# A change to a kernel

A Trainium2 kernel in raw Bass. Each change is traced through the code before it is run; then its result is given, and at the end why.

## The inputs

From the reference program:

~~~python
kernel_name = 'mk_xattn_ffn_d1_seqx_r2_e8ff2b'
~~~

The reference program's inputs, by name, type and shape:

~~~text
x: float32 [2, 2048, 512]
ctx_768: float32 [2, 77, 384]
L0_xattn_Wq: float32 [512, 1024]
L0_xattn_Wk: float32 [384, 1024]
L0_xattn_Wv: float32 [384, 1024]
L0_xattn_Wout: float32 [1024, 512]
L0_xattn_bout: float32 [512]
L0_ffn_W_r: float32 [512, 512]
L0_ffn_W_k: float32 [512, 512]
L0_ffn_W_v: float32 [512, 512]
L0_ffn_mu_r: float32 [512]
L0_ffn_mu_k: float32 [512]
~~~

## The kernel

This version passes the check below. Parts that the changes do not touch are left out, as marked.

~~~python
from contextlib import ExitStack
import concourse.bass as bass
from concourse import mybir
F32 = mybir.dt.float32
F32R = mybir.dt.float32r
ALU = mybir.AluOpType
ACT = mybir.ActivationFunctionType
X = mybir.AxisListType.X
P = 128
Q = 32
HEADS = 8
STRETCH = 1.5
EPS = 1e-5
BANK = 512
def xattn_ffn(nc, x, ctx_768, Wq, Wk, Wv, Wout, bout, W_r, W_k, W_v, mu_r, mu_k, out):
    batches, seq, D = x.shape
    C = ctx_768.shape[2]
    J = ctx_768.shape[0] * ctx_768.shape[1]
# ... lines 19 to 21 left out
    DC = D // P
    CC = C // P
    TILES = batches * seq // P
# ... lines 25 to 35 left out
    REST = QK - FULL * Q
    BLOCKS = FULL + 2
    WIDE = BLOCKS * Q
    HIGH1, ONE1 = QK, QK + REST
    HIGH2, ONE2 = ONE1 + 1, ONE1 + 1 + REST
    assert Q < 2 * REST + 1 < 2 * Q and ONE2 < WIDE and FULL == 9
    HIGH_ROWS = ONE1 + 1 - (FULL + 1) * Q
    SPLIT = J // Q
    FIRST = J - SPLIT * Q
    assert 0 < FIRST < Q and Q - REST < REST
# ... lines 46 to 51 left out
    x_dram = nc.dram_tensor("x_rows", (TILES * P, D), F32, kind="Internal").ap()
    p_dram = nc.dram_tensor("prob_rows", (TILES * P, 4 * WIDE), F32, kind="Internal").ap()
    x2_dram = nc.dram_tensor("x2_rows", (TILES * P, D), F32, kind="Internal").ap()
    with ExitStack() as stack:
        base = -(-nc.sbuf_base // 64) * 64
        cursor = [base]
        def size_of(shape):
            n = 4
            for s in shape[1:]:
                n *= s
            return -(-n // 32) * 32
        def sb(name, shape, dt=F32, at=None):
            offset = cursor[0] if at is None else at
            if at is None:
                cursor[0] += size_of(shape)
            assert offset + size_of(shape) <= nc.sbuf_top, (name, offset, size_of(shape), nc.sbuf_top)
            return nc.alloc_sbuf_tensor_at(name, shape, dt, offset=offset)
        A_hi = sb("A_hi", [P, DC, HJ], F32R)
        A_lo = sb("A_lo", [P, DC, HJ], F32R)
        at_B = cursor[0]
        B_hi = sb("B_hi", [P, FULL, D], F32R)
# ... lines 73 to 81 stand in the diff
        handed = sb("handed", [P, D])
        xT_hi = sb("xT_hi", [P, DC, P], F32R)
        at_xT = cursor[0]
        xT = sb("xT", [P, DC, P])
        xT_lo = sb("xT_lo", [P, DC, P], F32R, at=at_xT)
        probs = sb("probs", [P, 4, WIDE])
        probs_high = probs[:].bitcast(F32R)
        at_probs_handed = cursor[0]
        probs_handed = sb("probs_handed", [P, 4, WIDE])
        at_pT = cursor[0]
        pT_hi = sb("pT_hi", [P, BLOCKS, P], F32R)
        at_pT_rows = cursor[0]
        pT = sb("pT", [P, BLOCKS, P])
        pT_lo = sb("pT_lo", [P, FULL, P], F32R, at=at_pT_rows)
        at_x2 = cursor[0]
        x2 = [sb(f"x2_{i}", [P, D]) for i in range(4)]
        at_mix = cursor[0]
        mixed, mixed_hi, mixed_lo = {}, {}, {}
        for w in "kr":
            at_mixed = cursor[0]
            mixed[w] = sb(f"x{w}", [P, DC, 2 * P])
            mixed_lo[w] = sb(f"x{w}_lo", [P, DC, 2 * P], F32R, at=at_mixed)
            mixed_hi[w] = sb(f"x{w}_hi", [P, DC, 2 * P], F32R)
        at_act = cursor[0]
        act = sb("act", [P, DC, 2 * P])
        act_lo = sb("act_lo", [P, DC, 2 * P], F32R, at=at_act)
        act_hi = sb("act_hi", [P, DC, 2 * P], F32R)
        at_gate = cursor[0]
        gate = [sb(f"gate{i}", [P, D]) for i in range(2)]
        delta = [sb(f"delta{i}", [P, DC, P], at=at_gate + i * size_of([P, D])) for i in range(2)]
        at_xn2T = cursor[0]
        xn2T = sb("xn2T", [P, DC, 2 * P + 1])
        identity = sb("identity", [P, P])
        mu = {"k": sb("mu_k_cols", [P, DC]), "r": sb("mu_r_cols", [P, DC])}
# ... lines 116 to 129 left out
        neg_max = sb("neg_max", [P, HEADS])
        row_sum = sb("row_sum", [P, HEADS])
        inv_sum = sb("inv_sum", [P, HEADS])
        ctx_sum = sb("ctx_sum", [P, CC])
        ctx_shift = sb("ctx_shift", [P, CC])
# ... lines 135 to 142 stand in the diff
        at += size_of([P, HEADS, J])
        ctx0 = sb("ctx0", [P, C], at=at)
        at += size_of([P, C])
        ctx1 = sb("ctx1", [J - P, C], at=at)
        at += size_of([P, C])
        wk = sb("wk", [P, CC, inner], at=at)
        at += size_of([P, CC, inner])
        wv = sb("wv", [P, CC, inner], at=at)
        assert at + size_of([P, CC, inner]) <= at_ffn_weights
        vT = sb("vT", [P, HEADS, J], at=at_pT)
        picked = sb("picked", [P, 4, 4, Q], at=at_pT_rows)
        bias_rows = sb("bias_rows", [P, D], at=at_pT_rows + size_of([P, 4, 4, Q]))
        x_early = sb("x_early", [P, D], at=at_x2 + 3 * size_of([P, D]))
        wout = sb("wout", [P, HEADS, D], at=at_mix)
# ... lines 157 to 162 stand in the diff
        def bank(name):
            return stack.enter_context(nc.psum_tensor(name, [P, BANK], F32))
        S = [bank(f"scores{i}") for i in range(3)]
        T = [bank(f"ffn{i}") for i in range(3)]
        O = bank("attended")
        XB = bank("spare")
        def sem(name):
            return stack.enter_context(nc.semaphore(name))
# ... lines 171 to 173 left out
        wv_loaded, wout_loaded, mu_loaded = sem("wv_loaded"), sem("wout_loaded"), sem("mu_loaded")
        ffn_loaded = {w: sem(f"ffn_{w}_loaded") for w in "krv"}
# ... lines 176 to 185 left out
        A_done, A_hi_ready, A_ready = sem("A_done"), sem("A_hi_ready"), sem("A_ready")
        values_done, vT_ready = sem("values_done"), sem("vT_ready")
        picked_cleared, picked_ready, bias_cleared, bias_loaded = (
            sem("picked_cleared"), sem("picked_ready"), sem("bias_cleared"), sem("bias_loaded"))
        B_done, B_hi_ready, B_ready = sem("B_done"), sem("B_hi_ready"), sem("B_ready")
        packed_rows_ready, packed_hi_ready, packed_lo_ready, packed_part_ready, packed_ready = (
# ... lines 192 to 197 stand in the diff
        xn_stored, xn_handed = sem("xn_stored"), sem("xn_handed")
        x_turned, xT_hi_ready, xT_ready = sem("x_turned"), sem("xT_hi_ready"), sem("xT_ready")
        scores_done = sem("scores_done")
        max_ready, exp_done, inv_ready = sem("max_ready"), sem("exp_done"), sem("inv_ready")
        normalised_early, normalised_late, high_ready, probs_ready = (
# ... lines 203 to 211 left out
        mixed_ready = {w: sem(f"x{w}_ready") for w in "kr"}
        mixed_hi_ready = {w: sem(f"x{w}_hi_ready") for w in "kr"}
        mixed_split = {w: sem(f"x{w}_split") for w in "kr"}
# ... lines 215 to 221 left out
        def begun(n):
            return not isinstance(n, int) or n >= 0
        def is_tile(t):
            return not isinstance(t, int) or 0 <= t < TILES
        def is_pair(q):
            return not isinstance(q, int) or 0 <= q < PAIRS
        def turned_by_pe(t):
            return isinstance(t, int) and t < 2
        def is_last(t):
            return isinstance(t, int) and t == TILES - 1
# ... lines 232 to 243 left out
        def x_view(rows):
            return rows[:].rearrange("p (c k) -> p c k", k=P)
        def in_quarters(rows):
            return rows[:].rearrange("p (c q i) -> p c q i", q=4, i=Q)
        def by_quarter(rows):
            return rows[:].rearrange("p (q c i) -> p c q i", q=4, i=Q)
        def head_columns(h):
            return h // 2, slice((h % 2) * J, (h % 2 + 1) * J)
        WQ_BANKS = T + [XB]
        A_BANKS = [S, T]
        V_BANKS = [XB, T[0], T[1]]
        B_BANKS = [T[2], XB, T[0], T[1]]
        LAST_BANKS = [T[2], S[1]]
        W_BANKS = [T[2], XB, T[0], T[1]]
        block = stack.enter_context(nc.Block())
        @block.sync
        def _(sp):
            wk_rows = Wk.rearrange("(c p) n -> p c n", p=P)
            wq_rows = Wq.rearrange("(c p) n -> p c n", p=P)
            def load_rows(dst, src, loaded):
                sp.dma_start(dst[:], src.rearrange("(c p) n -> p c n", p=P)).then_inc(loaded, 16)
            sp.dma_start(ctx0[:], ctx_rows[0:P, :]).then_inc(ctx_loaded, 16)
            sp.dma_start(ctx1[:], ctx_rows[P:J, :]).then_inc(ctx_loaded, 16)
            for b, (h0, h1) in enumerate(HEAD_BANKS):
                sp.dma_start(wk[:, :, h0 * P:h1 * P], wk_rows[:, :, h0 * P:h1 * P]).then_inc(wk_loaded[b], 16)
                if b == 0:
                    sp.dma_start(x_in[0][:], xt[0:P, :]).then_inc(x_loaded[0], 16)
            for i in range(4):
                cols = slice(2 * i * P, 2 * (i + 1) * P)
                sp.dma_start(wq[:, :, cols], wq_rows[:, :, cols]).then_inc(wq_loaded[i], 16)
            sp.dma_start(x_in[1][:], xt[P:2 * P, :]).then_inc(x_loaded[1], 16)
            load_rows(wv, Wv, wv_loaded)
# ... lines 276 to 288 stand in the diff
                for row in (ONE1 % Q, ONE2 % Q):
                    sp.dma_start(bias_rows[row:row + 1, :], bias).then_inc(bias_loaded, 16)
            def store_x(t):
                sp.wait_ge(xn_ready, t + 1)
                sp.dma_start(x_dram[bass.ds(t * P, P), :], normed[:]).then_inc(xn_stored, 16)
            def hand(dram, t, landed):
                rows = dram[bass.ds(t * P, P), :].rearrange("(r i) (q k) -> q i r k", i=Q, q=4)
                for q in range(4):
                    sp.dma_start(handed[q * Q:(q + 1) * Q, :].rearrange("i (r k) -> i r k", r=4), rows[q]
                                 ).then_inc(landed, 16)
            def hand_x(t):
                sp.wait_ge(xn_stored, 16 * (t - 1))
                if begun(t - 5):
                    sp.wait_ge(xn2T_ready, t - 3)
                elif begun(t - 3):
                    sp.wait_ge(x_turned, t)
                hand(x_dram, t, xn_handed)
            def store_probs(t):
                sp.wait_ge(probs_ready, t + 1)
                sp.dma_start(p_dram[bass.ds(t * P, P), :], probs[:].rearrange("p q k -> p (q k)")
                             ).then_inc(probs_stored, 16)
            def hand_probs(t):
                sp.wait_ge(probs_stored, 16 * (t + 1))
                if begun(t - 1):
                    sp.wait_ge(probs_turned, t)
                rows = p_dram[bass.ds(t * P, P), :].rearrange("(r i) (q k) -> q i r k", i=Q, q=4)
                for q in range(4):
                    sp.dma_start(probs_handed[q * Q:(q + 1) * Q, :, :], rows[q]).then_inc(probs_landed, 16)
            def store_x2(t):
                sp.wait_ge(xn2_ready, t + 1)
                sp.dma_start(x2_dram[bass.ds(t * P, P), :], normed2[:]).then_inc(xn2_stored, 16)
            def hand_x2(t):
                sp.wait_ge(xn2_stored, 16 * (t + 1))
                if not begun(t - 1):
                    sp.wait_ge(x_turned, 5)
                elif begun(t - 2) and is_tile(t + 3):
                    sp.wait_ge(x_turned, t + 4)
                else:
                    sp.wait_ge(xn2T_ready, t)
                hand(x2_dram, t, xn2_handed)
            def load_x(t, slot):
                sp.wait_ge(x2_ready, t - 3)
                sp.dma_start(x_in[slot][:], xt[bass.ds(t * P, P), :]).then_inc(x_loaded[slot], 16)
            def store(q, j, slot):
                sp.wait_ge(out_ready, 2 * q + j + 1)
                sp.dma_start(yt[bass.ds((2 * q + j) * P, P), :], x2[slot][:]).then_inc(stored[slot], 16)
            def store_last():
                rows = yt[(TILES - 1) * P:TILES * P, :]
                for i in range(2):
                    cols = slice(i * D // 2, (i + 1) * D // 2)
                    sp.wait_ge(last_ready, i + 1)
                    sp.dma_start(rows[:, cols], x2[3][:, cols]).then_inc(stored[3], 16)
# ... lines 341 to 362 left out
            sp.wait_ge(consts_ready, 1)
# ... lines 364 to 381 left out
            turns(sp, step)
            store(PAIRS - 1, 0, 2)
            store_last()
            for i in range(4):
                sp.wait_ge(stored[i], 16 * (GROUPS + i // 3))
        @block.tensor
        def _(te):
            def three_passes(psum, left, right, first, last):
                te.matmul(psum, left[0], right[0], start=first, stop=False)
                te.matmul(psum, left[0], right[1], start=False, stop=False)
                return te.matmul(psum, left[1], right[0], start=False, stop=last)
            def turn_x(t):
                te.wait_ge(xn_ready, t + 1)
                if begun(t - 1):
                    te.wait_ge(xT_ready, t)
                rows = normed2 if t else normed
                for c in range(DC):
                    last = te.transpose(O[:, c * P:(c + 1) * P], rows[:, c * P:(c + 1) * P], identity[:])
# ... lines 400 to 411 stand in the diff
                if begun(t - 1):
                    te.wait_ge(x2_ready, t)
                for g, (c0, c1) in enumerate(P_GROUPS):
                    te.wait_ge(pT_ready, 3 * t + g + 1)
                    for c in range(c0, min(c1, FULL)):
                        if isinstance(t, int) and t == 0:
                            te.wait_ge(B_ready, c + 1)
                        three_passes(O[:], (pT_hi[:, c, :], pT_lo[:, c, :]), (B_hi[:, c, :], B_lo[:, c, :]),
                                     c == 0, False)
                if isinstance(t, int) and t == 0:
                    te.wait_ge(packed_ready, 2)
                te.matmul(O[:], pT_hi[:, FULL, :], B_packed[:, 0, :], start=False, stop=False)
                last = te.matmul(O[:], pT_hi[:, FULL + 1, :], B_packed[:, 1, :], start=False, stop=True)
                last.then_inc(attended, 1)
            def ffn_rows(bank, parts, j, weights, ready=None):
                for c in range(DC):
                    if ready and c % 2 == 0:
                        te.wait_ge(ready[0], ready[1] + c // 2)
                    rows = tuple(p[:, c, j * P:(j + 1) * P] for p in parts)
                    last = three_passes(bank[:], rows, tuple(w[:, c, :] for w in weights), c == 0, c == DC - 1)
                return last
            def gate_rows(q, j):
# ... lines 434 to 440 stand in the diff
                te.wait_ge(mixed_split["k"], 2 * q + 2)
                for j in range(2):
                    if begun(q - 1):
                        te.wait_ge(gated, 2 * q + j - 1)
                    for m in (2 * j, 2 * j + 1):
                        for c in range(DC):
                            cols = tuple(w[:, c, m * P:(m + 1) * P] for w in WT["k"])
                            last = three_passes(T[1 + j][:, (m % 2) * 2 * P:(m % 2 + 1) * 2 * P], cols,
# ... lines 449 to 451 left out
            def value_rows(q, j):
                te.wait_ge(square_ready, 2 * q + j + 1)
                ffn_rows(T[1 + j], (act_hi, act_lo), j, WT["v"], (act_split, 2 * q + 1)).then_inc(kv_done, 1)
            def turn_last_x2():
                te.wait_ge(xn2_ready, TILES)
                te.wait_ge(exp_done, 3 * TILES)
                for c in range(DC):
                    last = te.transpose(S[0][:, c * P:(c + 1) * P], normed2[:, c * P:(c + 1) * P], identity[:])
                last.then_inc(last_turned, 1)
            def last_value_rows():
                rows = tuple(a[:, :, P:2 * P] for a in (act_hi, act_lo))
                te.wait_ge(square_ready, 2 * PAIRS)
                for i, bank in enumerate(LAST_BANKS):
                    cols = slice(i * D // 2, (i + 1) * D // 2)
                    for c in range(DC):
                        last = three_passes(bank[:, 0:D // 2], tuple(r[:, c, :] for r in rows),
                                            tuple(w[:, c, cols] for w in WT["v"]), c == 0, c == DC - 1)
# ... lines 469 to 489 stand in the diff
                    scores(t + 2)
                if is_tile(t):
                    attend(t)
                if is_pair(q) and half == 0:
                    gate_rows(q, 0)
                    key_columns(q)
                if is_pair(q) and half == 1:
                    gate_rows(q, 1)
                    value_rows(q, 0)
                    if is_last(t):
# ... lines 500 to 504 left out
            def values_out(c):
                bank = B_BANKS[c % len(B_BANKS)]
# ... lines 507 to 509 left out
                for q in range(4):
# ... lines 511 to 513 left out
                    elif c < FULL:
                        at = c * Q - (h % 2) * J
                        cols = vT[:, h, at:at + Q]
                    else:
                        cols = picked[:, q, 2 + c - FULL, :]
                    rows = bank[q * Q:(q + 1) * Q, :]
                    last = te.matmul(rows, cols, wout[:, 2 * q if c == SPLIT else h, :], start=True, stop=c != SPLIT)
                if c == SPLIT:
                    for q in range(4):
                        last = te.matmul(bank[q * Q:(q + 1) * Q, :], picked[:, q, 1, :], wout[:, 2 * q + 1, :],
# ... lines 524 to 538 left out
            for b, (h0, h1) in enumerate(HEAD_BANKS):
                te.wait_ge(wk_loaded[b], 16)
                for h in range(h0, h1):
                    for c in range(CC):
                        last = te.matmul(S[b][:, (h - h0) * J:(h - h0 + 1) * J], wk[:, c, h * P:(h + 1) * P],
                                         ctxT_keys[:, c, :], start=(c == 0), stop=(c == CC - 1))
                last.then_inc(keys_done, 1)
            for h in range(HEADS):
# ... lines 547 to 552 left out
                for c in range(DC):
                    last = te.transpose(WQ_BANKS[h % len(WQ_BANKS)][:, c * P:(c + 1) * P],
                                        wq[:, c, h * P:(h + 1) * P], identity[:])
                last.then_inc(wq_turned, 1)
            turn_x(0)
            for c in range(DC):
                if c >= 2:
                    te.wait_ge(A_ready, 3 * (c - 1))
                for b, (h0, h1) in enumerate(HEAD_BANKS):
# ... lines 562 to 571 left out
                    last.then_inc(A_done, 1)
            te.wait_ge(wv_loaded, 16)
            te.wait_ge(ctxT_ready, 1)
            for b, (h0, h1) in enumerate(HEAD_BANKS):
                if b:
                    te.wait_ge(A_ready, 3 * (DC - 1) + b)
                for h in range(h0, h1):
                    for c in range(CC):
# ... lines 580 to 599 stand in the diff
        @block.scalar
        def _(act_e):
            copy = nc.scalar.copy
            def x_norm(t, slot):
                act_e.wait_ge(shift1_ready, t + 1)
                if begun(t - 3):
                    act_e.wait_ge(xn_stored, 16 * (t - 2))
                elif begun(t - 2):
                    act_e.wait_ge(x_turned, 1)
                to = x_view((normed, normed2)[t]) if turned_by_pe(t) else by_quarter(normed)
                rows = x_in[slot] if slot is not None else x_early
                rows = x_view(rows) if turned_by_pe(t) else in_quarters(rows)
                nc.scalar.activation(to, rows, ACT.Identity, bias=shift1[:], scale=rstd1[:]).then_inc(xn_ready, 1)
            def x2_norm(t, slot):
                act_e.wait_ge(shift2_ready, t + 1)
                if begun(t - 1):
# ... lines 616 to 629 stand in the diff
                    if begun(t - 1):
                        act_e.wait_ge(probs_stored, 16 * t)
                act_e.wait_ge(max_ready, 3 * t + b + 1)
                for h in range(h0, h1):
                    q, cols = head_columns(h)
                    last = nc.scalar.activation(probs[:, q, cols], S[b][:, (h - h0) * J:(h - h0 + 1) * J],
                                                ACT.Exp, bias=neg_max[:, h:h + 1], accum_out=row_sum[:, h:h + 1])
                last.then_inc(exp_done, 1)
            def normalise_early(t):
                act_e.wait_ge(inv_ready, 2 * t + 1)
                for h in range(EARLY):
                    q, cols = head_columns(h)
                    last = nc.scalar.mul(probs[:, q, cols], probs[:, q, cols], inv_sum[:, h:h + 1])
                last.then_inc(normalised_early, 1)
            def pack_hi(t):
                act_e.wait_ge(normalised_early, t + 1)
                act_e.wait_ge(normalised_late, t + 1)
                rest = probs[:, :, FULL * Q:QK]
                copy(probs_high[:, :, HIGH1:HIGH1 + REST], rest)
                copy(probs_high[:, :, HIGH2:HIGH2 + REST], rest).then_inc(high_ready, 1)
            def probs_hi(t, g):
                c0, c1 = P_GROUPS[g]
                if g == 0:
                    act_e.wait_ge(probs_turned, t + 1)
                    if begun(t - 1):
                        act_e.wait_ge(attended, t)
                copy(pT_hi[:, c0:c1, :], pT[:, c0:c1, :]).then_inc(pT_hi_ready, 1)
            def mixed_high(w, t, half):
                cols = slice(half * P, (half + 1) * P)
                act_e.wait_ge(mixed_ready[w], t + 1)
                copy(mixed_hi[w][:, :, cols], mixed[w][:, :, cols]).then_inc(mixed_hi_ready[w], 1)
            def squares_hi(q):
                if begun(q - 1):
                    act_e.wait_ge(kv_done, 2 * q)
                for j in range(2):
                    act_e.wait_ge(square_ready, 2 * q + j + 1)
                    copy(act_hi[:, 2 * j:2 * j + 2, :], act[:, 2 * j:2 * j + 2, :]).then_inc(act_hi_ready, 1)
            def squares(q, j):
                if j == 0 and begun(q - 1):
                    act_e.wait_ge(kv_done, 2 * q)
                act_e.wait_ge(k_done, 2 * q + j + 1)
                a = act[:, 2 * j:2 * j + 2, :]
                nc.scalar.activation(a, T[1 + j][:].rearrange("p (c k) -> p c k", k=2 * P), ACT.Relu
                                     ).then_inc(relu_ready, 1)
                act_e.wait_ge(relu_ready, 2 * q + j + 1)
                nc.scalar.activation(a, a, ACT.Square).then_inc(square_ready, 1)
            def open_gate(q, half, t):
                act_e.wait_ge(r_done, 2 * q + half + 1)
                if is_tile(t - 1) and not is_last(t - 1):
                    act_e.wait_ge(mixed_ready["r"], t)
# ... lines 680 to 692 stand in the diff
                if c < FULL:
                    copy(B_hi[:, c, :], bank[:]).then_inc(B_hi_ready, 1)
                else:
                    copy(B_packed[:, 0, :], bank[:]).then_inc(packed_ready, 1)
            def packed_values_hi():
                act_e.wait_ge(packed_rows_ready, 1)
                copy(packed_high[:], packed_rows[:]).then_inc(packed_hi_ready, 1)
            def step(g, s):
# ... lines 701 to 706 left out
                if is_tile(t + 2):
                    for b in range(3):
                        exponentials(t + 2, b)
# ... lines 710 to 726 left out
            act_e.wait_ge(ctxT_keys_ready, 1)
            copy(ctxT[:], XB[:, 0:CC * J].rearrange("p (c j) -> p c j", j=J)).then_inc(ctxT_ready, 1)
            for b, (h0, h1) in enumerate(HEAD_BANKS):
                act_e.wait_ge(keys_done, b + 1)
                copy(kT[:, h0:h1, :], S[b][:, 0:(h1 - h0) * J].rearrange("p (h j) -> p h j", j=J)
                     ).then_inc(kT_ready, 1)
            x_norm(0, 0)
            for h in range(0, HEADS, 2):
                act_e.wait_ge(wq_turned, h + 1)
                copy(wqT[:, h, :], WQ_BANKS[h % len(WQ_BANKS)][:]).then_inc(wqT_even_ready, 1)
            for c in range(DC):
                for b, (h0, h1) in enumerate(HEAD_BANKS):
                    act_e.wait_ge(A_done, 3 * c + b + 1)
                    copy(A_hi[:, c, h0 * J:h1 * J], A_BANKS[c % 2][b][:, 0:(h1 - h0) * J]).then_inc(A_hi_ready, 1)
                if c == 0:
                    x_hi(0)
                if c == 1:
                    x_norm(1, 1)
            x_norm(2, 2)
            for b, (h0, h1) in enumerate(HEAD_BANKS):
# ... lines 747 to 762 stand in the diff
            values_hi(0)
            exponentials(1, 2)
            for c in range(1, 3):
                values_hi(c)
            x_hi(2)
# ... lines 768 to 780 left out
            for b in range(3):
                exponentials(2, b)
            x_hi(3)
            normalise_early(2)
            pack_hi(2)
# ... lines 786 to 793 stand in the diff
            normalise_early(3)
            pack_hi(3)
            x2_norm(1, 1)
            for i in range(3):
                probs_hi(2, i)
            mixed_high("k", 0, 0)
            mixed_high("r", 0, 0)
            turns(act_e, step)
        @block.vector
        def _(dve):
            v = nc.vector
            def low_part(dst, value, hi):
                return v.tensor_tensor(dst, value, hi.bitcast(F32), ALU.subtract)
            def statistics(rows, raw, stats, raw_ready, stats_ready, t):
                v.bn_stats(raw[:], rows[:]).then_inc(raw_ready, 1)
# ... lines 809 to 811 left out
            def x_statistics(t, slot, loads):
                if slot is None:
                    dve.wait_ge(early_loaded, 16)
                else:
                    dve.wait_ge(x_loaded[slot], 16 * loads)
                if begun(t - 1):
                    dve.wait_ge(shift1_ready, t)
                statistics(x_in[slot] if slot is not None else x_early, raw1, stats1, raw1_ready, stats1_ready, t)
            def turn_blocks(dst, src, width):
                blocks = "p (r k i) -> p r k i"
                return v.transpose(dst.rearrange("p k (r i) -> p r k i", i=Q),
                                   src.rearrange(blocks, r=4, k=width, i=Q))
            def x_turn(t):
                dve.wait_ge(xn_handed, 64 * (t - 1))
                dve.wait_ge(scores_done, 3 * t)
# ... lines 827 to 833 stand in the diff
                if is_last(t):
                    dve.wait_ge(last_turned, 1)
                    v.tensor_copy(xn2T[:, :, 1 + half * P:1 + (half + 1) * P], x_view(S[0])).then_inc(xn2T_ready, 1)
                    return
                dve.wait_ge(xn2_handed, 64 * (t + 1))
                turn_blocks(xn2T[:, :, 1 + half * P:1 + (half + 1) * P], handed[:], DC).then_inc(xn2T_ready, 1)
            def probs_turn(t):
                dve.wait_ge(probs_landed, 64 * (t + 1))
                if begun(t - 1):
# ... lines 843 to 846 left out
            def probs_lo(t, g):
# ... lines 848 to 850 left out
                low_part(pT_lo[:, c0:c1, :], pT[:, c0:c1, :], pT_hi[:, c0:c1, :]).then_inc(pT_ready, 1)
            def maxima(t, b):
                h0, h1 = HEAD_BANKS[b]
                dve.wait_ge(scores_done, 3 * t + b + 1)
                v.tensor_reduce(neg_max[:, h0:h1], S[b][:, 0:(h1 - h0) * J].rearrange("p (h j) -> p h j", j=J),
                                X, ALU.max, negate=True).then_inc(max_ready, 1)
            def inverse_early(t):
                dve.wait_ge(exp_done, 3 * t + 2)
                if begun(t - 1):
                    dve.wait_ge(normalised_early, t)
                v.reciprocal(inv_sum[:, 0:EARLY], row_sum[:, 0:EARLY]).then_inc(inv_ready, 1)
            def normalise_late(t):
# ... lines 863 to 867 left out
                v.tensor_tensor(heads, heads, scale, ALU.mult).then_inc(normalised_late, 1)
            def pack_lo(t):
                dve.wait_ge(high_ready, t + 1)
                rest = probs[:, :, FULL * Q:QK]
                low_part(rest, rest, probs_high[:, :, HIGH1:HIGH1 + REST]).then_inc(probs_ready, 1)
            def add_x(t, g, slot):
                dve.wait_ge(attended, t + 1)
                if begun(t - 4):
                    dve.wait_ge(stored[slot], 16 * g)
                v.tensor_tensor(x2[slot][:], O[:], x_in[slot][:], ALU.add).then_inc(x2_ready, 1)
# ... lines 878 to 881 left out
            def mix(t, half, pair):
# ... lines 883 to 893 left out
                elif begun(t - 3):
                    dve.wait_ge(out_ready, t - 2)
                v.tensor_tensor(change, xn2T[:, :, cols], xn2T[:, :, before], ALU.subtract).then_inc(delta_ready, 1)
                dve.wait_ge(delta_ready, t + 1)
                for w in "kr":
                    if begun(pair - 1):
# ... lines 900 to 903 left out
                    for c in range(DC):
                        last = v.scalar_tensor_tensor(out=mixed[w][:, c, before], in0=change[:, c, :],
                                                      scalar=mu[w][:, c:c + 1], in1=xn2T[:, c, before],
                                                      op0=ALU.mult, op1=ALU.add)
                    last.then_inc(mixed_ready[w], 1)
            def mixed_low(w, t, half):
                cols = slice(half * P, (half + 1) * P)
                dve.wait_ge(mixed_hi_ready[w], t + 1)
                low_part(mixed_lo[w][:, :, cols], mixed[w][:, :, cols], mixed_hi[w][:, :, cols]
                         ).then_inc(mixed_split[w], 1)
            def squares_lo(q):
                for j in range(2):
                    dve.wait_ge(act_hi_ready, 2 * q + j + 1)
                    low_part(act_lo[:, 2 * j:2 * j + 2, :], act[:, 2 * j:2 * j + 2, :],
                             act_hi[:, 2 * j:2 * j + 2, :]).then_inc(act_split, 1)
            def open_values(q, j):
                dve.wait_ge(gate_ready, 2 * q + j + 1)
                dve.wait_ge(kv_done, 2 * q + j + 1)
                v.scalar_tensor_tensor(out=gate[j][:], in0=gate[j][:], scalar=1.0, in1=T[1 + j][:],
                                       op0=ALU.add, op1=ALU.mult).then_inc(gated, 1)
            def last_rows():
                dve.wait_ge(gate_ready, 2 * PAIRS)
                for i, bank in enumerate(LAST_BANKS):
                    cols = slice(i * D // 2, (i + 1) * D // 2)
                    dve.wait_ge(last_done, i + 1)
                    v.scalar_tensor_tensor(out=gate[1][:, cols], in0=gate[1][:, cols], scalar=1.0,
# ... lines 930 to 944 stand in the diff
            def pack_values():
                dve.wait_ge(bias_loaded, 32)
                dve.wait_ge(B_done, BLOCKS)
                v.tensor_tensor(packed_rows[:], B_BANKS[(FULL + 1) % len(B_BANKS)][:], bias_rows[:], ALU.add
                                ).then_inc(packed_rows_ready, 1)
            def pack_values_lo():
                dve.wait_ge(packed_hi_ready, 1)
                dve.wait_ge(rows_marked, 1)
                low_part(packed_part[:], packed_rows[:], packed_high[:]).then_inc(packed_lo_ready, 1)
                dve.wait_ge(packed_lo_ready, 1)
                v.tensor_scalar(packed_part[:], packed_part[:], low_rows[:], None, ALU.mult).then_inc(packed_part_ready, 1)
                dve.wait_ge(packed_part_ready, 1)
                v.scalar_tensor_tensor(out=B_packed[:, 1, :], in0=packed_high[:].bitcast(F32), scalar=high_rows[:],
                                       in1=packed_part[:], op0=ALU.mult, op1=ALU.add).then_inc(packed_ready, 1)
            def step(g, s):
                t, q, half = place(g, s)
                pair = q if half == 0 else q + 1
                if half == 0 and is_pair(q - 1) and not is_last(t - 1):
# ... lines 963 to 967 left out
                if is_tile(t + 2):
                    for b in range(3):
                        maxima(t + 2, b)
# ... lines 971 to 982 left out
                if is_last(t - 1):
                    open_values(q - 1, 1)
                if is_tile(t + 3):
                    x_lo(t + 3)
# ... lines 987 to 1000 left out
            v.tensor_scalar(ctx_shift[:], ctx_sum[:], (1.0 - STRETCH) * SCALE / J, None, ALU.mult
                            ).then_inc(ctx_shifted, 1)
            dve.wait_ge(ctx_shifted, 1)
            for c in range(CC):
                last = v.tensor_scalar(ctxT_keys[:, c, :], ctx_view[:, c, :], STRETCH * SCALE, ctx_shift[:, c:c + 1],
                                       ALU.mult, ALU.add)
# ... lines 1007 to 1012 left out
            for c in range(DC):
                for b, (h0, h1) in enumerate(HEAD_BANKS):
                    dve.wait_ge(A_hi_ready, 3 * c + b + 1)
                    low_part(A_lo[:, c, h0 * J:h1 * J], A_BANKS[c % 2][b][:, 0:(h1 - h0) * J],
                             A_hi[:, c, h0 * J:h1 * J]).then_inc(A_ready, 1)
# ... lines 1018 to 1034 stand in the diff
            values_lo(0)
            x_turn(2)
            inverse_early(1)
            values_lo(1)
            normalise_late(1)
            values_lo(2)
            x_lo(2)
# ... lines 1042 to 1051 left out
            for b in range(3):
                maxima(2, b)
            inverse_early(2)
            x_turn(3)
            normalise_late(2)
            x_lo(3)
            pack_lo(2)
            add_x(0, 0, 0)
# ... lines 1060 to 1067 stand in the diff
            x_turn(4)
            normalise_late(3)
            x_lo(4)
            pack_lo(3)
            add_x(1, 0, 1)
            x2_turn(0, 0, 0)
# ... lines 1074 to 1080 stand in the diff
            turns(dve, step)
            last_rows()
        @block.gpsimd
        def _(pool):
            gp = nc.gpsimd
            def inverse_root(stats, var, rstd, shift, stats_ready, var_ready, rstd_ready, shift_ready, norm_ready, n):
                pool.wait_ge(stats_ready, n + 1)
                if begun(n - 1):
                    pool.wait_ge(norm_ready, n)
                pool.nop(nofuse=True)
                gp.tensor_scalar(var[:], stats[:, 1:2], EPS, 1.0, ALU.add, ALU.mult).then_inc(var_ready, 1)
# ... lines 1092 to 1095 left out
                gp.tensor_scalar(shift[:], stats[:, 0:1], rstd[:], -1.0, ALU.mult, ALU.mult).then_inc(shift_ready, 1)
# ... lines 1097 to 1110 left out
            def output(q, j, slot):
                pool.wait_ge(gated, 2 * q + j + 1)
                gp.tensor_tensor(x2[slot][:], gate[j][:], x2[slot][:], ALU.add).then_inc(out_ready, 1)
            def pick_columns():
                pool.wait_ge(vT_ready, 3)
# ... lines 1116 to 1137 left out
            gp.memset(identity[:], 0.0).then_inc(identity_zeroed, 1)
# ... lines 1139 to 1152 left out
            gp.tensor_scalar(low_rows[:], high_rows[:], -1.0, 1.0, ALU.mult, ALU.add).then_inc(rows_marked, 1)
# ... lines 1154 to 1184 left out
~~~

## The check

Each version is built for the chip and then run in the instruction-level simulator with its race detector on. The run must end, and the outputs must be finite and agree with the reference within bounds. A version can fail by a data race, a semaphore race, a deadlock, NaN or inf, wrong values, a read of memory that it has not written, or a refusal by the build. The simulator fills memory that was never written with NaN and refuses most reads of bytes that still belong to an earlier tile.

## Change 1, to the kernel above

~~~diff
--- before.py
+++ after.py
@@ -73,9 +73,12 @@
         B_lo = sb("B_lo", [P, FULL, D], F32R)
         B_packed = sb("B_packed", [P, 2, D], F32R)
         at_ffn_weights = cursor[0]
-        WT = {}
+        WT, turned_w = {}, {}
         for w in ("k", "r", "v"):
-            WT[w] = (sb(f"W{w}T_hi", [P, DC, D], F32R), sb(f"W{w}T_lo", [P, DC, D], F32R))
+            hi, at_low = sb(f"W{w}T_hi", [P, DC, D], F32R), cursor[0]
+            WT[w] = (hi, sb(f"W{w}T_lo", [P, DC, D], F32R))
+            if w != "v":
+                turned_w[w] = sb(f"W{w}T", [P, DC, D], at=at_low)
         x_in = [sb(f"x_in{i}", [P, D]) for i in range(4)]
         normed = sb("normed", [P, D])
         normed2 = sb("normed2", [P, D])
@@ -135,8 +138,8 @@
         wq = sb("wq", [P, DC, inner], at=at_ffn_weights)
         wqT = sb("wqT", [P, HEADS, D], at=at_ffn_weights + size_of([P, DC, inner]))
         at_raw = at_ffn_weights + 2 * size_of([P, DC, inner])
-        raw_w = {"k": sb("raw_wk", [P, DC, D], at=at_raw),
-                 "r": sb("raw_wr", [P, DC, D], at=at_raw + size_of([P, DC, D])),
+        raw_w = {"k": sb("raw_wk", [P, 4 * DC, P], at=at_raw),
+                 "r": sb("raw_wr", [P, 4 * DC, P], at=at_raw + size_of([P, DC, D])),
                  "v": sb("raw_wv", [P, DC, D], at=at_act)}
         at = at_B
         kT = sb("kT", [P, HEADS, J], at=at)
@@ -157,6 +160,7 @@
         assert at_mix + size_of([P, HEADS, D]) <= at_act
         ctxT = sb("ctxT", [P, CC, J], at=at_probs_handed)
         ctxT_keys = sb("ctxT_keys", [P, CC, J], at=at_probs_handed + size_of([P, CC, J]))
+        x1T = (sb("x1T_hi", [P, DC, P], F32R, at=at_gate), sb("x1T_lo", [P, DC, P], F32R, at=at_gate + size_of([P, D])))
         packed_high = sb("packed_high", [P, D], F32R, at=at_gate)
         packed_part = sb("packed_part", [P, D], at=at_gate + size_of([P, D]))
         packed_rows = sb("packed_rows", [P, D], at=at_xn2T)
@@ -192,6 +196,7 @@
             sem("packed_rows_ready"), sem("packed_hi_ready"), sem("packed_lo_ready"), sem("packed_part_ready"),
             sem("packed_ready"))
         W_turned, W_hi_ready, W_ready = sem("W_turned"), sem("W_hi_ready"), sem("W_ready")
+        Wv_turned, Wv_hi_ready, Wv_ready = sem("Wv_turned"), sem("Wv_hi_ready"), sem("Wv_ready")
         raw1_ready, stats1_ready, var1_ready, rstd1_ready, shift1_ready, xn_ready = (
             sem("raw1_ready"), sem("stats1_ready"), sem("var1_ready"), sem("rstd1_ready"), sem("shift1_ready"),
             sem("xn_ready"))
@@ -276,13 +281,19 @@
             sp.dma_start(x_in[2][:], xt[2 * P:3 * P, :]).then_inc(x_loaded[2], 16)
             load_rows(wout, Wout, wout_loaded)
             sp.dma_start(x_in[3][:], xt[3 * P:4 * P, :]).then_inc(x_loaded[3], 16)
-            load_rows(raw_w["k"], W_k, ffn_loaded["k"])
-            load_rows(raw_w["r"], W_r, ffn_loaded["r"])
+            def load_quarters(w, src):
+                rows = src.rearrange("(b i) (q k) -> q i b k", i=Q, q=4)
+                for q in range(4):
+                    sp.dma_start(raw_w[w][q * Q:(q + 1) * Q, :, :], rows[q]).then_inc(ffn_loaded[w], 16)
+            load_quarters("k", W_k)
+            load_quarters("r", W_r)
             sp.dma_start(x_early[:], xt[4 * P:5 * P, :]).then_inc(early_loaded, 16)
             load_rows(raw_w["v"], W_v, ffn_loaded["v"])
             with nc.allow_non_contiguous_dma(reason="two vectors of 512 as columns"):
                 for w, src in (("k", mu_k), ("r", mu_r)):
-                    sp.dma_start(mu[w][:], src.rearrange("(c p) -> p c", p=P)).then_inc(mu_loaded, 16)
+                    for q in range(4):
+                        part = src[q * P:(q + 1) * P].rearrange("(k i) -> i k", i=Q)
+                        sp.dma_start(mu[w][q * Q:(q + 1) * Q, :], part).then_inc(mu_loaded, 16)
             def load_bias():
                 sp.wait_ge(bias_cleared, 1)
                 bias = bout.rearrange("(a d) -> a d", a=1)
@@ -400,12 +411,13 @@
                 last.then_inc(x_turned, 1)
             def scores(t):
                 te.wait_ge(xT_ready, t + 1)
+                hi, lo = x1T if isinstance(t, int) and t == 1 else (xT_hi, xT_lo)
                 for b, (h0, h1) in enumerate(HEAD_BANKS):
                     if begun(t - 1):
                         te.wait_ge(exp_done, 3 * t + b - 2)
                     n0, n1 = h0 * J, h1 * J
                     for c in range(DC):
-                        last = three_passes(S[b][:, 0:n1 - n0], (xT_hi[:, c, :], xT_lo[:, c, :]),
+                        last = three_passes(S[b][:, 0:n1 - n0], (hi[:, c, :], lo[:, c, :]),
                                             (A_hi[:, c, n0:n1], A_lo[:, c, n0:n1]), c == 0, c == DC - 1)
                     last.then_inc(scores_done, 1)
             def attend(t):
@@ -434,7 +446,8 @@
                 if begun(q - 1) or j:
                     te.wait_ge(gate_ready, 2 * q + j)
                 else:
-                    te.wait_ge(W_ready, 3 * DC)
+                    te.wait_ge(W_ready, 2 * DC)
+                    te.wait_ge(Wv_ready, DC)
                 te.wait_ge(mixed_split["r"], 2 * q + j + 1)
                 ffn_rows(T[0], (mixed_hi["r"], mixed_lo["r"]), j, WT["r"]).then_inc(r_done, 1)
             def key_columns(q):
@@ -469,21 +482,16 @@
                     last.then_inc(last_done, 1)
             def turn_weights(chunks):
                 for n in chunks:
-                    w, c = "krv"[n // DC], n % DC
-                    te.wait_ge(ffn_loaded[w], 16)
+                    te.wait_ge(ffn_loaded["v"], 16)
                     if n >= len(W_BANKS):
-                        te.wait_ge(W_ready, n - len(W_BANKS) + 1)
-                    elif n:
-                        te.wait_ge(vT_ready, n)
-                    else:
-                        te.wait_ge(A_ready, 3 * DC)
-                    if n == 2 * DC:
+                        te.wait_ge(Wv_ready, n - len(W_BANKS) + 1)
+                    if n == 0:
                         te.wait_ge(B_ready, FULL)
                         te.wait_ge(packed_ready, 2)
                     to = W_BANKS[n % len(W_BANKS)]
                     for m in range(DC):
-                        last = te.transpose(to[:, m * P:(m + 1) * P], raw_w[w][:, m, c * P:(c + 1) * P], identity[:])
-                    last.then_inc(W_turned, 1)
+                        last = te.transpose(to[:, m * P:(m + 1) * P], raw_w["v"][:, m, n * P:(n + 1) * P], identity[:])
+                    last.then_inc(Wv_turned, 1)
             def step(g, s):
                 t, q, half = place(g, s)
                 if is_tile(t + 2):
@@ -580,20 +588,18 @@
                         last = te.matmul(V_BANKS[b][:, (h - h0) * J:(h - h0 + 1) * J], wv[:, c, h * P:(h + 1) * P],
                                          ctxT[:, c, :], start=(c == 0), stop=(c == CC - 1))
                 last.then_inc(values_done, 1)
-            turn_weights(range(0, 4))
+            turn_x(1)
             te.wait_ge(A_ready, 3 * DC)
             scores(0)
-            turn_x(1)
-            turn_weights(range(4, 8))
             scores(1)
             te.wait_ge(wout_loaded, 16)
+            te.wait_ge(vT_ready, 3)
             te.wait_ge(picked_ready, 1)
-            te.wait_ge(W_ready, 8)
             for c in range(BLOCKS):
                 values_out(c)
             scores(2)
             attend(0)
-            turn_weights(range(8, 12))
+            turn_weights(range(0, 4))
             scores(3)
             attend(1)
             turns(te, step)
@@ -616,14 +622,14 @@
                     act_e.wait_ge(xn2_stored, 16 * t)
                 else:
                     act_e.wait_ge(x_turned, 2)
-                to = x_view(normed2) if is_last(t) else by_quarter(normed2)
-                rows = x_view(x2[slot]) if is_last(t) else in_quarters(x2[slot])
+                to = in_quarters(normed2) if is_last(t) else normed2[:]
+                rows = by_quarter(x2[slot]) if is_last(t) else x2[slot][:]
                 nc.scalar.activation(to, rows, ACT.Identity, bias=shift2[:], scale=rstd2[:]).then_inc(xn2_ready, 1)
             def x_hi(t):
                 act_e.wait_ge(x_turned, t + 1)
-                if begun(t - 1):
+                if begun(t - 2):
                     act_e.wait_ge(scores_done, 3 * t)
-                copy(xT_hi[:], x_view(O) if turned_by_pe(t) else xT[:]).then_inc(xT_hi_ready, 1)
+                copy((x1T[0] if isinstance(t, int) and t == 1 else xT_hi)[:], x_view(O) if turned_by_pe(t) else xT[:]).then_inc(xT_hi_ready, 1)
             def exponentials(t, b):
                 h0, h1 = HEAD_BANKS[b]
                 if b == 0:
@@ -680,13 +686,13 @@
                 else:
                     act_e.wait_ge(out_ready, 2 * q - 1 + half)
                 nc.scalar.activation(gate[half][:], T[0][:], ACT.Tanh, scale=0.5).then_inc(gate_ready, 1)
-            def weights_hi(n):
-                w, c = "krv"[n // DC], n % DC
-                act_e.wait_ge(W_turned, n + 1)
+            def weights_hi(w, c):
                 if w == "v":
-                    nc.scalar.mul(WT[w][0][:, c, :], W_BANKS[n % len(W_BANKS)][:], 0.5).then_inc(W_hi_ready, 1)
+                    act_e.wait_ge(Wv_turned, c + 1)
+                    nc.scalar.mul(WT[w][0][:, c, :], W_BANKS[c][:], 0.5).then_inc(Wv_hi_ready, 1)
                 else:
-                    copy(WT[w][0][:, c, :], W_BANKS[n % len(W_BANKS)][:]).then_inc(W_hi_ready, 1)
+                    act_e.wait_ge(W_turned, 4 * "kr".index(w) + 4)
+                    copy(WT[w][0][:, c, :], turned_w[w][:, c, :]).then_inc(W_hi_ready, 1)
             def values_hi(c):
                 act_e.wait_ge(B_done, c + 1)
                 bank = B_BANKS[c % len(B_BANKS)]
@@ -747,16 +753,15 @@
                 act_e.wait_ge(values_done, b + 1)
                 copy(vT[:, h0:h1, :], V_BANKS[b][:, 0:(h1 - h0) * J].rearrange("p (h j) -> p h j", j=J)
                      ).then_inc(vT_ready, 1)
-            for n in range(0, 4):
-                weights_hi(n)
-            exponentials(0, 0)
-            exponentials(0, 1)
             x_hi(1)
-            exponentials(0, 2)
-            for n in range(4, 8):
-                weights_hi(n)
+            for c in range(DC):
+                weights_hi("k", c)
+            for b in range(3):
+                exponentials(0, b)
             normalise_early(0)
             pack_hi(0)
+            for c in range(DC):
+                weights_hi("r", c)
             x_norm(3, 3)
             exponentials(1, 0)
             exponentials(1, 1)
@@ -786,8 +791,8 @@
             x2_norm(0, 0)
             for i in range(3):
                 probs_hi(1, i)
-            for n in range(8, 12):
-                weights_hi(n)
+            for c in range(DC):
+                weights_hi("v", c)
             for b in range(3):
                 exponentials(3, b)
             x_hi(4)
@@ -827,7 +832,8 @@
                 turn_blocks(xT[:], handed[:], DC).then_inc(x_turned, 1)
             def x_lo(t):
                 dve.wait_ge(xT_hi_ready, t + 1)
-                low_part(xT_lo[:], x_view(O) if turned_by_pe(t) else xT[:], xT_hi[:]).then_inc(xT_ready, 1)
+                hi, lo = x1T if isinstance(t, int) and t == 1 else (xT_hi, xT_lo)
+                low_part(lo[:], x_view(O) if turned_by_pe(t) else xT[:], hi[:]).then_inc(xT_ready, 1)
             def x2_turn(t, half, pair):
                 if half == 1 and begun(pair - 1):
                     dve.wait_ge(halo_kept, pair)
@@ -930,15 +936,21 @@
                                            in1=bank[:, 0:D // 2], op0=ALU.add, op1=ALU.mult).then_inc(last_gated, 1)
                     dve.wait_ge(last_gated, i + 1)
                     v.tensor_tensor(x2[3][:, cols], gate[1][:, cols], x2[3][:, cols], ALU.add).then_inc(last_ready, 1)
-            def weights_lo(n):
-                hi, lo = WT["krv"[n // DC]]
-                bank = W_BANKS[n % len(W_BANKS)]
-                dve.wait_ge(W_hi_ready, n + 1)
-                if n // DC == 2:
-                    v.scalar_tensor_tensor(out=lo[:, n % DC, :], in0=bank[:], scalar=0.5, in1=hi[:, n % DC, :].bitcast(F32),
-                                           op0=ALU.mult, op1=ALU.subtract).then_inc(W_ready, 1)
+            def weights_turn(w, blocks):
+                dve.wait_ge(ffn_loaded[w], 64)
+                to = turned_w[w][:].rearrange("p k (b r i) -> p b r k i", r=4, i=Q)
+                for b in blocks:
+                    rows = raw_w[w][:, 4 * b:4 * b + 4, :].rearrange("p r (k i) -> p r k i", i=Q)
+                    v.transpose(to[:, b], rows).then_inc(W_turned, 1)
+            def weights_lo(w, c):
+                hi, lo = WT[w][0][:, c, :], WT[w][1][:, c, :]
+                if w == "v":
+                    dve.wait_ge(Wv_hi_ready, c + 1)
+                    v.scalar_tensor_tensor(out=lo, in0=W_BANKS[c][:], scalar=0.5, in1=hi.bitcast(F32),
+                                           op0=ALU.mult, op1=ALU.subtract).then_inc(Wv_ready, 1)
                 else:
-                    low_part(lo[:, n % DC, :], bank[:], hi[:, n % DC, :]).then_inc(W_ready, 1)
+                    dve.wait_ge(W_hi_ready, DC * "kr".index(w) + c + 1)
+                    low_part(lo, turned_w[w][:, c, :], hi).then_inc(W_ready, 1)
             def values_lo(c):
                 dve.wait_ge(B_hi_ready, c + 1)
                 low_part(B_lo[:, c, :], B_BANKS[c % len(B_BANKS)][:], B_hi[:, c, :]).then_inc(B_ready, 1)
@@ -1018,17 +1030,22 @@
                 if c == 0:
                     x_lo(0)
             x_statistics(2, 2, 1)
-            for n in range(0, 4):
-                weights_lo(n)
+            weights_turn("k", range(0, 4))
+            x_lo(1)
+            for c in range(DC):
+                weights_lo("k", c)
             x_statistics(3, 3, 1)
-            for b in range(3):
-                maxima(0, b)
-            x_lo(1)
+            maxima(0, 0)
+            dve.wait_ge(A_done, 3 * DC)
+            weights_turn("r", range(0, 2))
+            maxima(0, 1)
+            weights_turn("r", range(2, 4))
+            maxima(0, 2)
             inverse_early(0)
-            for n in range(4, 8):
-                weights_lo(n)
             normalise_late(0)
             pack_lo(0)
+            for c in range(DC):
+                weights_lo("r", c)
             x_statistics(4, None, 1)
             for b in range(3):
                 maxima(1, b)
@@ -1060,8 +1077,8 @@
             probs_turn(1)
             for i in range(3):
                 probs_lo(1, i)
-            for n in range(8, 12):
-                weights_lo(n)
+            for c in range(DC):
+                weights_lo("v", c)
             for b in range(3):
                 maxima(3, b)
             inverse_early(3)
@@ -1074,7 +1091,7 @@
             probs_turn(2)
             for i in range(3):
                 probs_lo(2, i)
-            dve.wait_ge(mu_loaded, 32)
+            dve.wait_ge(mu_loaded, 128)
             mix(0, 0, 0)
             mixed_low("k", 0, 0)
             mixed_low("r", 0, 0)
~~~

### Trace

1. The diff, in order.
- `turned_w["k"/"r"]`: F32 [P, DC, D] at the bytes of `WkT_lo`, `WrT_lo`. `raw_wk`, `raw_wr` become [P, 16, P], same size.
- `x1T` hi/lo: 2048 bytes each at `at_gate`.
- Semaphores `Wv_turned`, `Wv_hi_ready`, `Wv_ready`.
- SP: W_k and W_r arrive as four quarter DMAs each (64 per semaphore); mu as four DMAs each (128 in all).
- PE: `scores(1)` reads `x1T`; `gate_rows` waits 2*DC and DC; only v is turned by PE; `turn_x(1)` moves ahead of `scores(0)`; `vT_ready` 3 replaces `W_ready` 8.
- ACT: `x2_norm` layouts; `x_hi` guard and target; `weights_hi(w, c)`; new order.
- DVE: `x_lo` target, `weights_turn`, `weights_lo(w, c)`, new order, `mu_loaded` 128.

2. Overlays. The bank-wide operands and the mu comment give D = 512, DC = 4; HEADS·P gives inner = 1024. `wq` takes 16384 bytes, exactly `WkT_hi`+`WkT_lo`; `wqT` takes `WrT_hi`+`WrT_lo`; `raw_wk` sits on `WvT_hi`, `raw_wr` on `WvT_lo`. In `hi, at_low = sb(...), cursor[0]` the cursor is read after hi is allocated, so `at_low` is where the lo tile goes.

3. Does `weights_turn("k")` overwrite `wq` while PE reads it? DVE has already passed `A_hi_ready` 12, hence `A_done` 12, and PE issued all the `wq` transposes before those matmuls. PE matmuls complete in program order by the Trainium skill's TensorE page. Closed.

4. Does `weights_turn("r")` overwrite `wqT`? `dve.wait_ge(A_done, 3 * DC)` stands directly before it. ACT writes `WrT_hi` only after `W_turned` 8, which lies behind that wait.

5. Load shape: `"(b i) (q k) -> q i b k"` on 512x512 gives rows[q] = [32, 16, 128], matching `raw_w[w][q*32:(q+1)*32, :, :]`. So raw[q·32+i, b', k'] = W[b'·32+i, q·128+k']. DVE waits for 64, the full sum of four DMAs, so no partial count is trusted.

6. Transpose for b: the input block [r, k] holds W[(4b+r)·32+i, q·128+k·32+j]. The 32x32 turn puts it at turned[q·32+j, k, b·128+r·32+i]. First trip b=0 fills columns 0..127; b=3 fills 384..511. Both views are p,4,4,32, the form `turn_blocks` uses. The contraction index at chunk k, partition q·32+j is now q·128+k·32+j, whereas it used to be k·128+q·32+j. Do the activations follow?

7. `hand` gives handed[q·32+i, r, k'] = normed2[r·32+i, q·128+k'], and `turn_blocks` gives xn2T[q·32+j, k, r·32+i] = normed2[row, q·128+k·32+j]. With `to = normed2[:]` and plain `x2` rows this is x2 column q·128+k·32+j: the same order as the weights.

8. Last tile: PE takes normed2 column c·128+q·32+i into chunk c, partition q·32+i. `in_quarters(normed2)` addresses that column at [c,q,i], and `by_quarter(x2[slot])` reads column q·128+c·32+i. The orders agree.

9. mu: `"(k i) -> i k"` of src[q·128:...] puts src[q·128+k·32+i] at mu[q·32+i, k]. That agrees too; 2·4·16 = 128 is what DVE waits for. W_v contracts over key features, whose order comes from W_k's rows, still natural in the free dimension; its PE path stays natural.

10. In-place split. ACT copies `turned_w[:, c]` to hi after `W_turned` 4 or 8; DVE then subtracts onto identical bytes after `W_hi_ready` c+1 or 4+c+1. The DVE write of turned reaches the DVE read through ACT's wait, so DVE's relaxed read-after-write is covered. The matmul operand is written through the F32R name.

11. WvT over raw: ACT writes `WvT_hi` after passing `W_turned` 8; DVE writes `WvT_lo` after `Wv_hi_ready`, which follows ACT's wait for 8. All DVE reads of raw are complete.

12. `x1T`. ACT writes hi after `x_turned` 2, DVE writes lo after `xT_hi_ready` 2, and `scores(1)` waits `xT_ready` 2. Could `packed_high` or `packed_part` land too early? Both follow `packed_rows_ready`, behind `B_done` 11, issued by PE after `scores(1)`. Gates and deltas come later still. `x_hi(2)` has begun(0), so it waits `scores_done` 6 before overwriting `xT_hi`.

13. Bank O: `turn_x(1)` waits `xT_ready` 1, after both readers of tile 0. `attend(0)` waits `pT_ready`, produced by DVE after `x_lo(1)`.

14. Removed waits. `W_ready` 8 before `values_out`: its banks are T2, XB, T0, T1. XB, T0, T1 were last read by ACT's vT copies, covered by `vT_ready` 3; T2 by A's c=3 split, covered by `A_ready` 12. For v, n=0 waits `B_ready` 9 and `packed_ready` 2, covering blocks 7 to 10 in all four banks; n ≥ 4 never occurs. `gate_rows(0, 0)` waits 8 and 4, so every weight part and bank is free.

15. Deadlock walk. PE: values, `turn_x(1)`, `scores(0)`, `scores(1)` waiting `exp_done` 1..3. ACT: vT copies, `x_hi(1)`, k hi (`W_turned` 4), exponentials(0). DVE: turn k, `x_lo(1)`, k lo, statistics 3, maximum 0, half of r, maximum 1, rest of r, maximum 2, `inverse_early(0)`. Each wait points to something earlier on another queue or on its own. ACT's `pack_hi(0)` needs `normalise_late(0)`, which DVE issues before waiting for r hi; ACT's r hi needs `W_turned` 8, already issued. `values_hi(0)` needs `values_out(0)`, after `scores(1)` only. No cycle.

16. `x_norm(2, 2)` needs statistics 2, issued before the turns; `x_norm(3, 3)` needs statistics 3, issued before maximum 0. Left-out lines (116 to 129, parts of `values_out`) cannot be checked for further users of the gate bytes.

17. Weighing: no fault was found. The riskiest new access is the DVE turn into old `wqT` bytes, closed by `dve.wait_ge(A_done, 3 * DC)`; the contraction permutation is matched in weights, rows, last tile and mu. The forecast is a pass.

Verdict before the run: it passes the check (chance of passing: 90 in 100).

### Result

The version passed the check. It also gave the right result on a Trainium2 chip.

## Why change 1 passed

A near version failed with a data race:

~~~text
PsumBankConflict: PSUM bank conflict (core 0): Activation READ(ffn2) and the earlier PE WRITE(ffn2) both use PSUM bank 5, partitions 0-31, and nothing orders them: the earlier instruction is PE instruction #322 and engine Activation is only synchronized with PE instructions through #319.
Prior Instruction I-1159 :  PE Matmult out=[dt.float32@ffn2_set+384:[[512, 128], [1, 128]]] in=[dt.float32@identity_95_set:[[128, 128], [1, 128]], dt.float32@raw_wv_121_set+1536:[[2048, 128], [1, 128]]] start_tensor_calc=True stop_tensor_calc=True is_transpose=True tile_size=(128, 128) tile_position=(0, 0)  update:S[Wv_turned]++1
[cut]
~~~

From that version to this one:

~~~diff
--- before.py
+++ after.py
@@ -492,5 +492,5 @@
                     for m in range(DC):
                         last = te.transpose(to[:, m * P:(m + 1) * P], raw_w["v"][:, m, n * P:(n + 1) * P], identity[:])
-                        last.then_inc(Wv_turned, 1)
+                    last.then_inc(Wv_turned, 1)
             def step(g, s):
                 t, q, half = place(g, s)
~~~

The rule comes from the code's counts. ACT's `weights_hi` waits `act_e.wait_ge(Wv_turned, c + 1)`, so each chunk may raise `Wv_turned` by only 1. A chunk is four transposes into one bank. This version puts `last.then_inc(Wv_turned, 1)` after the `m` loop, on the fourth. The Trainium skill's TensorE page says matmuls complete in program order, so the value c + 1 means that all four quarters of that bank are written.

The near version has the increment inside the loop, so the semaphore rises by 4 per chunk. For c = 0 ACT's wait for 1 is met by the m = 0 transpose. The message fits: the PE write at `ffn2_set+384` reads `raw_wv_121_set+1536`, which is m = 3, n = 0 (3·128 and 3·512), and `T[2]` is `W_BANKS[0]`. It is PE instruction #322, while ACT is synchronized through #319, the m = 0 transpose three earlier. ACT's read is likely the `nc.scalar.mul` of chunk 0, since the message gives only its engine and bank.

The Trainium skill's PSUM page says that two engines on one bank and quadrant at once raise a hardware error. The near version on a chip: not run.

The trace in hindsight. The forecast was right. No single step decided it; steps 6 to 9 (matching permutations) and 14 (bank waits) carry most of it. Step 1 lists `Wv_turned`, but no step tests where it is incremented against `Wv_turned, c + 1`, the place where the near version broke.

Step 17's "closed by `dve.wait_ge(A_done, 3 * DC)`" is true, since that wait suffices, but the wait is redundant: DVE has already passed `A_hi_ready` 12, which ACT raises only after `A_done` 12, as step 3 says.

Step 15's "Each wait points to something earlier on another queue" was asserted for queues partly left out, and step 16 left earlier users of the gate bytes open. Step 15's "after `scores(1)` only" is false as written: PE also waits for `wout_loaded` 16, `vT_ready` 3 and `picked_ready` 1 before `values_out(0)`. The simulator pass settles the queues and the gate bytes for the simulator; the chip run adds a right result.

To carry over. When a change adds a semaphore for a PSUM bank filled by several transposes, count the increments per bank against the consumer's wait value and check that the increment that meets it comes no earlier than the last write: with a wait for `c + 1`, as here, that means outside the inner loop.
